# A change to a kernel

A Trainium2 kernel in raw Bass. Each change is traced through the code before it is run; then its result is given, and at the end why.

## The inputs

The reference program's inputs, by name, type and shape:

~~~text
x: float32 [16, 256, 256]
ctx_1024: float32 [16, 256, 256]
mask_BxS2_if1: int32 [16, 256]
L0_attn_w_qkv: float32 [768, 256]
L0_attn_w_proj: float32 [256, 256]
L0_attn_q_norm_w: float32 [16]
L0_attn_k_norm_w: float32 [16]
L0_xattn_Wq: float32 [256, 256]
L0_xattn_Wk: float32 [256, 256]
L0_xattn_Wv: float32 [256, 256]
L0_xattn_Wo: float32 [256, 256]
L0_ffn_routing_token: float32 [256]
L0_ffn_gamma_l: float32 [256]
L0_ffn_w1_l: float32 [128, 256]
L0_ffn_b1_l: float32 [128]
L0_ffn_w2_l: float32 [256, 128]
L0_ffn_b2_l: float32 [256]
L0_ffn_gamma_h: float32 [256]
L0_ffn_w1_h: float32 [1024, 256]
L0_ffn_b1_h: float32 [1024]
L0_ffn_w2_h: float32 [256, 1024]
L0_ffn_b2_h: float32 [256]
~~~

## The kernel

This version passes the check below. Parts that the changes do not touch are left out, as marked.

~~~python
from contextlib import ExitStack
import numpy as np
import concourse.bass as bass
from concourse import mybir
B, T, D, H = 16, 256, 256, 16
HD = D // H
P = 128
TT = T // P
C = D // P
HC = P // HD
TERMS_Q = (0, 0, 0, 1, 1, 2)
TERMS_K = (0, 1, 2, 0, 1, 0)
# ... lines 13 to 17 left out
VW = 32
HG = 4
NG = H // HG
FCH = 9
LIGHT = FCH - 1
BIG = -1e30
NORM_EPS, LN_EPS = 1e-6, 1e-5
def build(nc, io):
    f32, bf16, i32 = mybir.dt.float32, mybir.dt.bfloat16, mybir.dt.int32
    ALU, ACT, AX = mybir.AluOpType, mybir.ActivationFunctionType, mybir.AxisListType
    ctx = ExitStack()
    with ctx:
        def sb(name, shape, dt=f32):
            return ctx.enter_context(nc.sbuf_tensor(name, shape, dt))
        def sem(name):
            return ctx.enter_context(nc.semaphore(name))
        wqk1 = sb("wqk1", [P, C, 2 * D]); wv1 = sb("wv1", [P, C, D]); wo1 = sb("wo1", [P, C, D])
        wq2 = sb("wq2", [P, C, D]); wk2 = sb("wk2", [P, C, D]); wv2 = sb("wv2", [P, C, D])
        wo2 = sb("wo2", [P, C, D])
        w1 = sb("w1", [P, C, FCH * P]); w2 = sb("w2", [P, FCH, D])
        b1 = sb("b1", [P, FCH]); b2 = sb("b2", [P, 2, D]); b2sum = sb("b2sum", [P, D])
        gam = sb("gam", [P, 2, C])
        cs = sb("cs", [P, TT, 2, HD // 2])
# ... lines 41 to 58 stand in the diff
        half_ = sb("half_", [P, TT, 2 * H])
        nat = [None] + [[sb(f"nat{a}{s}", [P, 3, C * T], bf16) for s in "qk"] for a in (1, 2)]
        rest = [None] + [[sb(f"rest{a}{s}", [P, C * T]) for s in "qk"] for a in (1, 2)]
        stk = [None] + [[sb(f"stk{a}{s}", [K_ALL, H, T], bf16) for s in "qk"] for a in (1, 2)]
        va = [None] + [sb(f"va{a}", [P, TT, H, VW]) for a in (1, 2)]
# ... lines 64 to 66 left out
        mp = [None] + [sb(f"mp{a}", [P, TT, 3, H], bf16) for a in (1, 2)]
        mT = [None] + [sb(f"mT{a}", [3 * H, T], bf16) for a in (1, 2)]
        pr = sb("pr", [P, 2 * HG, 3 * P])
        oT = [None] + [sb(f"oT{a}", [P, NG, T]) for a in (1, 2)]
        rden = [None] + [sb(f"rden{a}", [P, TT, H]) for a in (1, 2)]
        on = [None] + [sb(f"on{a}", [P, TT, D]) for a in (1, 2)]
        onT = [None] + [sb(f"onT{a}", [P, C, T]) for a in (1, 2)]
        g = sb("g", [P, FCH, T])
        nd = [None] + [[nc.dram_tensor(f"nd{a}{s}", [3, C, P, T], bf16) for s in "qk"] for a in (1, 2)]
        md = [None] + [nc.dram_tensor(f"md{a}", [3, H * T], bf16) for a in (1, 2)]
        kb = nc.dram_tensor("kb", [B, T], bf16)
# ... lines 78 to 83 stand in the diff
        s_kb = sem("keybias_stored"); s_pool = sem("pool_step")
        s_xT = sem("xT_loaded"); s_ctxT = sem("ctxT_loaded"); s_x0 = sem("x0_loaded")
        s_qk1 = sem("qk1_ready"); s_sq = sem("squares_ready"); s_ss = sem("dve_ss"); s_rr = sem("rr_ready"); s_ms = sem("meansq_ready")
        s_qn = sem("qn_ready"); s_rot = sem("pool_rot"); s_rope = sem("rope_ready")
        s_v = two("v_ready"); s_va = two("va_ready")
        s_nat = two("nat_ready"); s_hi = two("hi_ready"); s_rest = two("dve_rest"); s_mid = two("dve_mid")
# ... lines 90 to 92 left out
        s_st = two("scoresT_ready"); s_exp = two("exp_ready"); s_prob = two("probs_ready")
        s_pv = two("out_ready"); s_oT = two("outT_copied"); s_ott = two("outtok_ready")
        s_rd = two("dve_rden"); s_on = two("on_ready"); s_ont = two("onT_ready"); s_onT = two("onT_copied")
        s_o = [None, sem("proj1_ready"), sem("proj2_ready"), sem("ffn_ready")]
        s_y = [None] + [sem(f"dve_y{a}") for a in (1, 2, 3)]
        s_bn = [None] + [sem(f"dve_bn{a}") for a in (1, 2, 3)]
        s_mv = [None] + [sem(f"dve_mv{a}") for a in (1, 2, 3)]
        s_rs = [None] + [sem(f"dve_rs{a}") for a in (1, 2, 3)]
        s_ve = [None] + [sem(f"var{a}_ready") for a in (1, 2, 3)]
# ... lines 102 to 108 stand in the diff
                return
            eng.wait_ge(s, value)
        def wait_apart(eng, *waits):
            waits = [(s, v if isinstance(v, int) else eng.to_reg(v)) for s, v in waits]
# ... lines 113 to 126 stand in the diff
            def load(dst, src, s):
                sp.dma_start(dst, src).then_inc(s, 16)
            load(maski[:, :], io["mask"], s_kb)
# ... lines 130 to 159 left out
            def maxima(a, b):
                wait_apart(sp, (s_mT[a], b + 1))
                wait_apart(sp, (s_ml[a], 16 * b))
                load(md[a].ap().rearrange("p (h t) -> (p h) t", h=H), mT[a][:, :], s_md[a])
                wait_apart(sp, (s_md[a], 16 * (b + 1)))
                load(stk[a][0][ROW_MAX:ROW_MAX + 3, :, :], md[a].ap().rearrange("p (h t) -> p h t", h=H), s_ml[a])
            def tokens(dram, b):
                return dram[bass.ds(b, 1)].rearrange("o (t p) d -> p (o t) d", p=P)
# ... lines 168 to 196 stand in the diff
                    sp.wait_ge(s_nd[a][s], 16 * B)
                sp.wait_ge(s_md[a], 16 * B)
        @block.tensor
        def _(pe):
            def mm(out, lhsT, rhs, start, stop, check=False):
                return nc.tensor.matmul(out, lhsT, rhs, start=start, stop=stop, skip_group_check=check)
            def tok_proj(out, src, t, w, lo, n):
                for c in range(C):
                    last = mm(out, src[:, c, t * P:(t + 1) * P], w[:, c, lo:lo + n], c == 0, c == C - 1)
                return last
            def dim_proj(out, w, lo, src):
                for c in range(C):
                    last = mm(out, w[:, c, lo:lo + P], src[:, c, :], c == 0, c == C - 1)
                return last
            def four_transposes(k, src):
                for c in range(C):
                    for t in range(TT):
# ... lines 214 to 240 stand in the diff
                    last = dim_proj(bank[2][:, c * T:(c + 1) * T], wq2, c * P, x1T)
                last.then_inc(s_nat[2], 1)
# ... lines 243 to 297 stand in the diff
                        h = HG * gr + j
                        out = bank[OT_BANK][VW * j:VW * (j + 1), :]
                        if key == 0:
                            mm(out[:, 0:T], va[a][:, 0, h, :], pr[:, h % (2 * HG), 0:T], True, False, True)
# ... lines 302 to 327 stand in the diff
                    wait(pe, s_y[3], b)
                if t == 0:
                    pe.wait_ge(s_g, FCH * b + j + 1)
                last = mm(bank[FFN_BANK][:, t * D:(t + 1) * D], g[:, j, t * P:(t + 1) * P], w2[:, j, :],
# ... lines 332 to 435 stand in the diff
                    act.wait_ge(s_x[2], TT * b + t + 1)
                    nc.scalar.activation(sq2[:, t, :], xo[2][:, t, :], ACT.Square,
                                         accum_out=ss2[:, t:t + 1]).then_inc(s_ss2, 1)
# ... lines 439 to 461 stand in the diff
                dve.wait_ge(s_mx[a], H * (b + 1))
                V.tensor_copy(nm[a][:, 0, :], mx[a][:, :, 0])
                V.tensor_tensor(nm[a][:, 1, :], mx[a][:, :, 1], mx[a][:, :, 2], ALU.min).then_inc(s_nm[a], 1)
# ... lines 465 to 470 left out
                V.tensor_copy(mp[a][:, :, 1, :], nr[a][:, :, :]).then_inc(s_nm[a], 1)
                dve.wait_ge(s_nm[a], 4 * b + 4)
                V.tensor_tensor(mp[a][:, :, 2, :], nr[a][:, :, :], mp[a][:, :, 1, :], ALU.subtract).then_inc(s_mp[a], 1)
# ... lines 474 to 480 stand in the diff
                V.tensor_copy(oT[a][:, gr, :], bank[OT_BANK][:, 0:T]).then_inc(s_oT[a], 1)
# ... lines 482 to 488 stand in the diff
                    V.tensor_tensor(on[a][:, t, :].rearrange("p (h d) -> p h d", d=HD), o[:, :, 0:HD],
                                    rden[a][:, t, :].rearrange("p (h o) -> p h o", o=1).to_broadcast([P, H, HD]),
                                    ALU.mult).then_inc(s_on[a], 1)
            def layer_norm(a, b, k, resid):
# ... lines 493 to 502 left out
                dve.wait_ge(s_mv[a], TT * (b + 1))
                wait(dve, s_rs[a], b)
                V.tensor_scalar(ve[a][:, :], mv[a][:, :, 1], LN_EPS, None, ALU.add).then_inc(s_ve[a], 1)
# ... lines 506 to 511 stand in the diff
                    wait(dve, s_out, 16 * b)
                for t in range(TT):
                    V.tensor_scalar(xo[a][:, t, :], y[a][:, t, :], mv[a][:, t, 0:1], rstd[a][:, t:t + 1],
                                    ALU.subtract, ALU.mult).then_inc(s_x[a], 1)
            def scale2(b):
                dve.wait_ge(s_ss2, TT * (b + 1))
                wait(dve, s_sc2, b)
                V.tensor_scalar(ssm[:, :], ss2[:, :], 1e-24, None, ALU.max).then_inc(s_ssm, 1)
                dve.wait_ge(s_sc2, b + 1)
# ... lines 521 to 570 stand in the diff
            V.tensor_scalar(maskf[:, :], maskf[:, :], 0.0, None, ALU.is_equal).then_inc(s_setup, 1)
            dve.wait_ge(s_setup, 2)
# ... lines 573 to 585 left out
            for t in range(TT):
                for s in range(2):
                    for half in range(2):
                        d = slice(half * h2, (half + 1) * h2)
                        V.tensor_tensor(ropeC[:, t, s, d], cs[:, t, 0, :], nw[:, s, d], ALU.mult).then_inc(s_setup, 1)
# ... lines 591 to 597 stand in the diff
            h2 = HD // 2
            def power(out, base, done, ready, b):
                pool.wait_ge(ready, b + 1)
# ... lines 601 to 654 stand in the diff
            G.memset(half_[:, :, :], -0.5)
            G.memset(cmask[:, :, :], 0.0).then_inc(s_pool, 1)
            for a in (1, 2):
                G.memset(va[a][:, :, :, :], 0.0).then_inc(s_pool, 1)
            pool.wait_ge(s_pool, 5)
# ... lines 660 to 673 stand in the diff
    import numpy as _np
    import concourse.bacc as _bacc
# ... lines 676 to 678 left out
    half = HD // 2
# ... lines 680 to 694 left out
    feed, io = {}, {}
# ... lines 696 to 698 left out
        io[name] = nc.dram_tensor(f"in_{name}", value.shape, _mybir.dt.from_np(value.dtype), kind="ExternalInput").ap()
# ... lines 700 to 703 left out
~~~

## The check

Each version is built for the chip and then run in the instruction-level simulator with its race detector on. The run must end, and the outputs must be finite and agree with the reference within bounds. A version can fail by a data race, a semaphore race, a deadlock, NaN or inf, wrong values, a read of memory that it has not written, or a refusal by the build. The simulator fills memory that was never written with NaN and refuses most reads of bytes that still belong to an earlier tile. The race detector takes semaphore waits and drains, with what follows from them, as order. Queue order serves between TensorE's matmuls and transposes, except in the row-tile case below; on another engine it does not order a compute instruction's write after an earlier compute instruction's read, whatever the distance. It also counts as data races, when nothing orders them, two engines on one PSUM bank and 32-partition quadrant, reads included; two matmuls from different row tiles of one tiling mode into one bank and quadrant; and two Pool instructions in which different Q7 cores both read or both write the same 16 partitions, the cores being counted from each operand's start partition. A wait on an engine's compute instruction covers its earlier compute instructions. Most reads of SBUF or PSUM bytes last written under another tensor's name are refused, padding included.

## Change 1, to the kernel above

~~~diff
--- before.py
+++ after.py
@@ -41,18 +41,18 @@
         nw = sb("nw", [P, 2, HD])
         ropeC = sb("ropeC", [P, TT, 2, HD]); ropeS = sb("ropeS", [P, TT, 2, HD])
         idf = sb("idf", [P, P]); idb = sb("idb", [P, P], bf16)
-        cmask = sb("cmask", [P, 3, P], bf16)
+        cmask = sb("cmask", [P, 2, P], bf16)
         maski = sb("maski", [B, T], i32); maskf = sb("maskf", [B, T]); maskb = sb("maskb", [B, T], bf16)
         xT = sb("xT", [P, C, T]); ctxT = sb("ctxT", [P, C, T]); x1T = sb("x1T", [P, C, T])
         xnT = sb("xnT", [P, C, T])
-        x0 = sb("x0", [P, TT, D])
+        x0 = sb("x0", [P, TT, D]); x1c = sb("x1c", [P, TT, D])
         y = [None, sb("y1", [P, TT, D]), sb("y2", [P, TT, D]), sb("y3", [P, TT, D])]
         st = [None] + [sb(f"st{a}", [P, TT, 6]) for a in (1, 2, 3)]
         mv = [None] + [sb(f"mv{a}", [P, TT, 2]) for a in (1, 2, 3)]
         rstd = [None] + [sb(f"rstd{a}", [P, TT]) for a in (1, 2, 3)]
         ve = [None] + [sb(f"ve{a}", [P, TT]) for a in (1, 2, 3)]
         xo = [None, sb("x1", [P, TT, D]), sb("x2", [P, TT, D]), sb("x3", [P, TT, D])]
-        sq = sb("sq", [P, TT, 2 * D]); ss = sb("ss", [P, TT, 2 * H]); rr = sb("rr", [P, TT, 2 * H]); ms = sb("ms", [P, TT, 2 * H])
+        sq = sb("sq", [P, TT, 2 * D]); ss = sb("ss", [P, TT, 2 * H]); rr = sb("rr", [P, TT, 2 * H]); ms = sb("ms", [P, TT, 2 * H]); nt = sb("nt", [P, TT, 2 * H])
         qn = sb("qn", [P, TT, 2 * D]); rot = sb("rot", [P, TT, 2 * D]); qr = sb("qr", [P, TT, 2 * D])
         sq2 = sb("sq2", [P, TT, D]); ss2 = sb("ss2", [P, TT]); xn = sb("xn", [P, TT, D])
         x2b = sb("x2b", [P, TT, D]); rr2 = sb("rr2", [P, TT]); ssm = sb("ssm", [P, TT])
@@ -78,6 +78,8 @@
         bank = [ctx.enter_context(nc.psum_tensor(f"bank{i}", [P, 512], f32)) for i in range(8)]
         bankb = [bk[:, :].bitcast(bf16) for bk in bank]
         FFN_BANK, OT_BANK = 7, 6
+        MAX_BANK, TOK_BANK, DIM_BANK, PROJ_BANK = (None, 5, 3), (None, 2, 4), (None, 2, 2), (None, 6, 3)
+        SPLIT_BANK = (None, (4, 5), (2, 3))
         def two(name):
             return [None, sem(name + "1"), sem(name + "2")]
         s_weights = sem("weights_loaded"); s_const = sem("consts_ready"); s_setup = sem("setup_step")
@@ -102,7 +104,7 @@
         s_x = [None] + [sem(f"x{a}_ready") for a in (1, 2, 3)]
         s_x1t = sem("x1T_ready"); s_x1T = sem("x1T_copied")
         s_ss2 = sem("ss2_ready"); s_sc2 = sem("scale2_ready"); s_ssm = sem("ssm_ready"); s_xn = sem("xn_ready")
-        s_xnt = sem("xnT_ready"); s_xnT = sem("xnT_copied"); s_x2b = sem("x2b_ready")
+        s_xnt = sem("xnT_ready"); s_xnT = sem("xnT_copied"); s_x2b = sem("x2b_ready"); s_x1c = sem("x1c_ready"); s_new = sem("dve_newton")
         s_h = sem("hidden_ready"); s_g = sem("gelu_ready"); s_out = sem("out_stored")
         def wait(eng, s, value):
             if isinstance(value, int) and value <= 0:
@@ -113,14 +115,15 @@
             eng.wait_ge(s_const, 1)
             for s, value in waits:
                 wait(eng, s, value)
-        def iterations(eng, step):
-            step(0, True, False, False)
-            step(1, True, True, False)
-            with eng.Fori(2, B - 1) as i:
-                step(i, True, True, True)
-            step(B - 1, True, True, True)
-            step(B, False, True, True)
-            step(B + 1, False, False, True)
+        def live(b):
+            return not isinstance(b, int) or 0 <= b < B
+        def iterations(step, eng):
+            for i in range(-1, 4):
+                step(i)
+            with eng.Fori(4, B - 1) as i:
+                step(i)
+            for i in range(B - 1, B + 3):
+                step(i)
         block = ctx.enter_context(nc.Block())
         @block.sync
         def _(sp):
@@ -168,29 +171,26 @@
             def dims(dram, b):
                 return dram[bass.ds(b, 1)].rearrange("o (c p) t -> p (o c) t", p=P)
             NSTK = [0, 2 * len(TERMS_Q), 2 * len(TERMS_Q) + 1]
-            def step(i, self_, cross, ffn):
-                if self_:
+            def step(i):
+                if live(i):
                     wait_apart(sp, (s_y[1], i))
                     load(x0[:, :, :], tokens(io["x"], i), s_x0)
-                if cross:
+                    maxima(1, i)
+                if live(i - 1):
                     stacks(2, i - 1)
-                if self_:
-                    stacks(1, i)
-                    if not isinstance(i, int) or i + 1 < B:
-                        wait_apart(sp, (s_v[1], i + 1))
-                        load(xT[:, :, :], dims(io["xT"], i + 1), s_xT)
+                if live(i):
                     wait_apart(sp, (s_v[2], i))
                     load(ctxT[:, :, :], dims(io["ctxT"], i), s_ctxT)
-                if cross:
+                if live(i - 3):
+                    wait_apart(sp, (s_x[3], TT * (i - 2)))
+                    load(tokens(io["out"], i - 3), xo[3][:, :, :], s_out)
+                if live(i - 1):
                     maxima(2, i - 1)
-                if self_:
-                    maxima(1, i)
-                if ffn:
-                    b = i - 2
-                    wait_apart(sp, (s_x[3], TT * (b + 1)))
-                    load(tokens(io["out"], b), xo[3][:, :, :], s_out)
-            load(xT[:, :, :], dims(io["xT"], 0), s_xT)
-            iterations(sp, step)
+                if live(i + 1):
+                    stacks(1, i + 1)
+                if live(i + 2):
+                    wait_apart(sp, (s_v[1], i + 2))
+                    load(xT[:, :, :], dims(io["xT"], i + 2), s_xT)
             sp.wait_ge(s_out, 16 * B)
             for a in (1, 2):
                 for s in range(2):
@@ -214,27 +214,25 @@
                         last = nc.tensor.transpose(bank[k][:, c * T + t * P:c * T + (t + 1) * P],
                                                    src[:, t, c * P:(c + 1) * P], idf[:, :])
                 return last
-            def qkv1(b):
+            def qk1(b):
                 pe.wait_ge(s_xT, 16 * (b + 1))
                 for t in range(TT):
-                    wait(pe, (s_onT[1], s_y[1])[t], b)
-                    tok_proj(bank[t][:, :], xT, t, wqk1, 0, 2 * D).then_inc(s_qk1, 1)
-                wait(pe, s_on[1], TT * b)
-                for t in range(TT):
-                    last = tok_proj(bank[4][:, t * D:(t + 1) * D], xT, t, wv1, 0, D)
+                    tok_proj(bank[(1, 4)[t]][:, :], xT, t, wqk1, 0, 2 * D).then_inc(s_qk1, 1)
+            def v1(b):
+                for t in range(TT):
+                    last = tok_proj(bank[0][:, t * D:(t + 1) * D], xT, t, wv1, 0, D)
                 last.then_inc(s_v[1], 1)
             def transpose_x1(b):
                 pe.wait_ge(s_x[1], TT * (b + 1))
-                four_transposes(5, xo[1]).then_inc(s_x1t, 1)
-            def qkv2(b, self_):
+                four_transposes(6, xo[1]).then_inc(s_x1t, 1)
+            def qkv2(b):
                 pe.wait_ge(s_ctxT, 16 * (b + 1))
+                wait(pe, s_y[2], b)
                 for c in range(C):
                     last = dim_proj(bank[3][:, c * T:(c + 1) * T], wk2, c * P, ctxT)
                 last.then_inc(s_nat[2], 1)
-                if self_:
-                    pe.wait_ge(s_va[1], b + 2)
-                for t in range(TT):
-                    last = tok_proj(bank[4][:, t * D:(t + 1) * D], ctxT, t, wv2, 0, D)
+                for t in range(TT):
+                    last = tok_proj(bank[0][:, t * D:(t + 1) * D], ctxT, t, wv2, 0, D)
                 last.then_inc(s_v[2], 1)
                 pe.wait_ge(s_x1T, b + 1)
                 for c in range(C):
@@ -243,55 +241,55 @@
             def transpose_xn(b):
                 pe.wait_ge(s_xn, TT * (b + 1))
                 four_transposes(5, xn).then_inc(s_xnt, 1)
-            def hidden(b, j, cross):
+            def hidden(b, j):
                 k = 4 + j % 2
                 if j == 0:
                     pe.wait_ge(s_xnT, b + 1)
-                    if cross:
-                        pe.wait_ge(s_va[2], b + 2)
+                    if live(b + 3):
+                        pe.wait_ge(s_qn, TT * (b + 4))
                 elif j >= 2:
                     pe.wait_ge(s_g, FCH * b + j - 1)
                 dim_proj(bank[k][:, 0:T], w1, j * P, xnT).then_inc(s_h, 1)
-            def transpose_qk1(b, cross):
+            def transpose_qk1(b):
                 pe.wait_ge(s_rope, TT * (b + 1))
-                if cross:
-                    pe.wait_ge(s_rest[2], 2 * b)
+                wait(pe, s_g, FCH * (b - 2))
                 for s in range(2):
-                    four_transposes(2 + s, qr[:, :, s * D:(s + 1) * D]).then_inc(s_nat[1], 1)
-            def scores(a, b, h, cross):
+                    four_transposes(4 + s, qr[:, :, s * D:(s + 1) * D]).then_inc(s_nat[1], 1)
+            def scores(a, b, h):
                 if h == 0:
                     pe.wait_ge(s_stk[a], 16 * (12 if a == 1 else 13) * (b + 1))
-                k = h % 2
+                    pe.wait_ge(s_va[a], b + 1)
+                if h == 1 and a == 2 and live(b + 2):
+                    pe.wait_ge(s_qn, TT * (b + 2) + 1)
                 if h >= 2:
                     pe.wait_ge(s_mx[a], H * b + h - 1)
-                elif a == 1 and cross:
-                    pe.wait_ge(s_mx[2], H * b + h - 1)
+                k = h % 2
                 q, kk = stk[a]
-                mm(bank[k][:, 0:3 * P], idb[:, :], cmask[:, :, :], True, False, True)
+                blocks = bank[k][:, 0:3 * P].rearrange("p (k t) -> p k t", k=3)
+                mm(blocks[:, 0:3:2, :], idb[:, :], cmask[:, :, :], True, False, True)
                 mm(bank[k][:, 0:P], q[0:K_MAX, h, 0:P], kk[0:K_MAX, h, 0:P], False, False, True)
                 mm(bank[k][:, P:3 * P], q[0:K_MAX, h, P:T], kk[0:K_MAX, h, :], False, True, True).then_inc(s_s[a], 1)
-            def transpose_max(a, b, cross, ffn):
-                bank_read = [(s_g, FCH * b)] if a == 2 and ffn else [(s_mT[2], b)] if a == 1 and cross else []
-                wait_apart(pe, (s_mp[a], b + 1), *bank_read)
-                for t in range(TT):
-                    last = nc.tensor.transpose(bankb[5][0:3 * H, t * P:(t + 1) * P], mp[a][:, t, :, :], idb[:, :])
+            def transpose_max(a, b):
+                wait_apart(pe, (s_mp[a], b + 1))
+                for t in range(TT):
+                    last = nc.tensor.transpose(bankb[MAX_BANK[a]][0:3 * H, t * P:(t + 1) * P], mp[a][:, t, :, :], idb[:, :])
                 last.then_inc(s_mt[a], 1)
-            def scores_t(a, b, h, cross):
+            def scores_t(a, b, h):
                 if h == 0:
                     pe.wait_ge(s_ml[a], 16 * (b + 1))
+                    if a == 1:
+                        wait(pe, s_rest[2], 2 * b)
                 k = 2 + h % 2
                 if h >= 2:
                     pe.wait_ge(s_exp[a], H * b + h - 1)
-                elif a == 1 and cross:
-                    pe.wait_ge(s_exp[2], H * b + h - 1)
                 q, kk = stk[a]
                 mm(bank[k][:, 0:T], kk[0:K_ALL, h, 0:P], q[0:K_ALL, h, :], True, True)
                 mm(bank[k][:, T:3 * P], kk[0:K_ALL, h, P:T], q[0:K_ALL, h, P:T], True, True).then_inc(s_st[a], 1)
             def values(a, b, gr):
                 pe.wait_ge(s_prob[a], H * b + HG * (gr + 1))
-                if gr == 0:
-                    pe.wait_ge(s_va[a], b + 1)
-                else:
+                if gr == 0 and a == 2 and live(b + 1):
+                    pe.wait_ge(s_y[1], b + 2)
+                if gr > 0:
                     pe.wait_ge(s_oT[a], NG * b + gr)
                 for key in range(2):
                     for j in range(HG):
@@ -302,26 +300,20 @@
                         else:
                             last = mm(out[:, P:T], va[a][:, 1, h, :], pr[:, h % (2 * HG), T:3 * P], False, True, True)
                 last.then_inc(s_pv[a], 1)
-            def out_tokens(a, b, self_, ffn):
+            def out_tokens(a, b):
                 pe.wait_ge(s_oT[a], NG * (b + 1))
-                if a == 2 and ffn:
-                    pe.wait_ge(s_g, FCH * b)
-                if a == 2 and self_:
-                    pe.wait_ge(s_mT[1], b + 2)
                 for t in range(TT):
                     for gr in range(NG):
-                        last = nc.tensor.transpose(bank[4 + t][:, gr * P:(gr + 1) * P],
+                        last = nc.tensor.transpose(bank[TOK_BANK[a] + t][:, gr * P:(gr + 1) * P],
                                                    oT[a][:, gr, t * P:(t + 1) * P], idf[:, :])
                     last.then_inc(s_ott[a], 1)
             def out_dims(a, b):
                 pe.wait_ge(s_on[a], TT * (b + 1))
-                four_transposes(0, on[a]).then_inc(s_ont[a], 1)
-            def out_proj(a, b, cross):
+                four_transposes(DIM_BANK[a], on[a]).then_inc(s_ont[a], 1)
+            def out_proj(a, b):
                 pe.wait_ge(s_onT[a], b + 1)
-                if a == 1 and cross:
-                    pe.wait_ge(s_y[2], b)
-                for t in range(TT):
-                    last = tok_proj(bank[1][:, t * D:(t + 1) * D], onT[a], t, (None, wo1, wo2)[a], 0, D)
+                for t in range(TT):
+                    last = tok_proj(bank[PROJ_BANK[a]][:, t * D:(t + 1) * D], onT[a], t, (None, wo1, wo2)[a], 0, D)
                 last.then_inc(s_o[a], 1)
             def ffn_out(b, t, j):
                 if t == 0 and j == 0:
@@ -332,104 +324,128 @@
                           j == 0, j == FCH - 1)
                 if t == TT - 1 and j == FCH - 1:
                     last.then_inc(s_o[3], 1)
-            def step(i, self_, cross, ffn):
-                if self_:
-                    qkv1(i)
-                if cross:
-                    transpose_x1(i - 1)
-                    qkv2(i - 1, self_)
-                if ffn:
-                    transpose_xn(i - 2)
+            def phase(heads, others):
+                for h in range(H + 1):
+                    for other in others.get(h, []):
+                        other()
+                    if heads and h < H:
+                        heads(h)
+            def step(i):
+                s, c, f, l = i, i - 1, i - 2, i - 3
+                out2 = {2: [lambda: out_tokens(2, f)], 7: [lambda: out_dims(2, f)],
+                        12: [lambda: out_proj(2, f)]} if live(f) else {}
+                phase((lambda h: scores(1, s, h)) if live(s) else None, out2)
+                if live(s):
+                    transpose_max(1, s)
+                if live(c):
+                    transpose_x1(c)
+                    qkv2(c)
+                if live(i + 1):
+                    qk1(i + 1)
+                others = {}
+                for j in range(FCH):
+                    if live(l):
+                        others.setdefault(2 * j if j < 8 else H - 1, []).append(lambda j=j: ffn_out(l, 1, j))
+                if live(f):
+                    others.setdefault(9, []).append(lambda: transpose_xn(f))
+                if live(s):
+                    for gr in range(NG):
+                        others.setdefault(min(HG * gr + HG + 2, H), []).append(lambda gr=gr: values(1, s, gr))
+                phase((lambda h: scores_t(1, s, h)) if live(s) else None, others)
+                others = {}
+                if live(s):
+                    others = {3: [lambda: out_tokens(1, s)], 7: [lambda: out_dims(1, s)],
+                              11: [lambda: out_proj(1, s)]}
+                if live(f):
                     for j in range(FCH):
-                        hidden(i - 2, j, cross)
-                if self_:
-                    transpose_qk1(i, cross)
-                for a, b, on_ in ((2, i - 1, cross), (1, i, self_)):
-                    if on_:
-                        for h in range(H):
-                            scores(a, b, h, cross)
-                        transpose_max(a, b, cross, ffn)
-                shares = [(t, j) for t in range(TT) for j in range(FCH)] if ffn else []
-                for a, b, on_ in ((2, i - 1, cross), (1, i, self_)):
-                    if on_:
-                        for h in range(H):
-                            scores_t(a, b, h, cross)
-                            if shares and h % 2:
-                                ffn_out(i - 2, *shares.pop(0))
-                            if h % HG == 1 and h > HG:
-                                values(a, b, h // HG - 1)
-                        values(a, b, NG - 1)
-                        if shares:
-                            ffn_out(i - 2, *shares.pop(0))
-                        out_tokens(a, b, self_, ffn)
-                        out_dims(a, b)
-                        out_proj(a, b, cross)
-                while shares:
-                    ffn_out(i - 2, *shares.pop(0))
+                        others.setdefault(1 + 3 * j // 2, []).append(lambda j=j: hidden(f, j))
+                phase((lambda h: scores(2, c, h)) if live(c) else None, others)
+                if live(c):
+                    transpose_max(2, c)
+                if live(i + 1):
+                    transpose_qk1(i + 1)
+                    v1(i + 1)
+                others = {}
+                if live(f):
+                    for j in range(FCH):
+                        others.setdefault(0 if j < 5 else 3 * (j - 5) + 1, []).append(lambda j=j: ffn_out(f, 0, j))
+                if live(c):
+                    for gr in range(NG):
+                        others.setdefault(min(HG * gr + HG + 2, H), []).append(lambda gr=gr: values(2, c, gr))
+                phase((lambda h: scores_t(2, c, h)) if live(c) else None, others)
             pe.wait_ge(s_weights, 16 * N_WEIGHTS)
             pe.wait_ge(s_const, 1)
             pe.wait_ge(s_setup, N_SETUP)
-            iterations(pe, step)
+            iterations(step, pe)
         @block.scalar
         def _(act):
             def copy(out, in_):
                 return nc.scalar.activation(out, in_, ACT.Copy)
-            def step(i, self_, cross, ffn):
-                if self_:
-                    b = i
+            def copy_v(a, b):
+                act.wait_ge(s_v[a], b + 1)
+                wait(act, s_pv[a], NG * b)
+                copy(va[a][:, :, :, 0:HD], bank[0][:, :].rearrange("p (t h d) -> p t h d", t=TT, h=H))\
+                    .then_inc(s_va[a], 1)
+            def copy_dims(dst, k):
+                return copy(dst[:, :, :], bank[k][:, :].rearrange("p (c t) -> p c t", c=C))
+            def copy_out(a, b):
+                act.wait_ge(s_ont[a], b + 1)
+                copy_dims(onT[a], DIM_BANK[a]).then_inc(s_onT[a], 1)
+            def exponentials(a, b, h):
+                act.wait_ge(s_st[a], H * b + h + 1)
+                if h >= 2 * HG:
+                    act.wait_ge(s_pv[a], NG * b + h // HG - 1)
+                else:
+                    if a == 1:
+                        wait(act, s_pv[2], NG * (b - 1) - 1 + h // HG)
+                    elif live(b + 1):
+                        act.wait_ge(s_pv[1], NG * (b + 2) - 1 + h // HG)
+                    else:
+                        act.wait_ge(s_pv[2], NG * b - 1 + h // HG)
+                nc.scalar.activation(pr[:, h % (2 * HG), :], bank[2 + h % 2][:, 0:3 * P], ACT.Exp, scale=HD ** -0.5)\
+                    .then_inc(s_exp[a], 1)
+            def step(i):
+                s, c, f = i, i - 1, i - 2
+                if live(f):
+                    copy_out(2, f)
+                if live(c):
+                    act.wait_ge(s_x1t, c + 1)
+                    wait(act, s_nat[2], 2 * c)
+                    copy_dims(x1T, 6).then_inc(s_x1T, 1)
+                    high_part(2, c, 1, 0)
+                    copy_v(2, c)
+                    high_part(2, c, 0, 1)
+                if live(f):
+                    norms(f)
+                if live(i + 1):
+                    b = i + 1
                     for t in range(TT):
                         act.wait_ge(s_qk1, TT * b + t + 1)
                         wait(act, s_ss, TT * b)
-                        nc.scalar.activation(sq[:, t, :], bank[t][:, :], ACT.Square).then_inc(s_sq, 1)
-                    act.wait_ge(s_v[1], b + 1)
-                    wait(act, s_pv[1], NG * b)
-                    copy(va[1][:, :, :, 0:HD], bank[4][:, :].rearrange("p (t h d) -> p t h d", t=TT, h=H))\
-                        .then_inc(s_va[1], 1)
-                if cross:
-                    b = i - 1
-                    act.wait_ge(s_x1t, b + 1)
-                    wait(act, s_nat[2], 2 * b)
-                    copy(x1T[:, :, :], bank[5][:, :].rearrange("p (c t) -> p c t", c=C))\
-                        .then_inc(s_x1T, 1)
-                    high_part(2, b, 1, 0)
-                    act.wait_ge(s_v[2], b + 1)
-                    wait(act, s_pv[2], NG * b)
-                    copy(va[2][:, :, :, 0:HD], bank[4][:, :].rearrange("p (t h d) -> p t h d", t=TT, h=H))\
-                        .then_inc(s_va[2], 1)
-                    high_part(2, b, 0, 1)
-                if ffn:
-                    b = i - 2
-                    act.wait_ge(s_xnt, b + 1)
-                    wait(act, s_h, FCH * b)
-                    copy(xnT[:, :, :], bank[5][:, :].rearrange("p (c t) -> p c t", c=C))\
-                        .then_inc(s_xnT, 1)
-                    for j in range(FCH):
-                        act.wait_ge(s_h, FCH * b + j + 1)
+                        nc.scalar.activation(sq[:, t, :], bank[(1, 4)[t]][:, :], ACT.Square).then_inc(s_sq, 1)
+                for h in range(H):
+                    if h == 11 and live(f):
+                        act.wait_ge(s_xnt, f + 1)
+                        wait(act, s_h, FCH * f)
+                        copy_dims(xnT, 5).then_inc(s_xnT, 1)
+                    if live(s):
+                        exponentials(1, s, h)
+                for j in range(FCH):
+                    if live(f):
+                        act.wait_ge(s_h, FCH * f + j + 1)
                         if j == 0:
-                            wait(act, s_o[3], b)
+                            wait(act, s_o[3], f)
                         nc.scalar.activation(g[:, j, :], bank[4 + j % 2][:, 0:T], ACT.Gelu, bias=b1[:, j:j + 1])\
                             .then_inc(s_g, 1)
-                if self_:
-                    for s in range(2):
-                        high_part(1, i, s, s)
-                for a, b, on_ in ((2, i - 1, cross), (1, i, self_)):
-                    if on_:
-                        for h in range(H):
-                            act.wait_ge(s_st[a], H * b + h + 1)
-                            slot = h % (2 * HG)
-                            if h >= 2 * HG:
-                                act.wait_ge(s_pv[a], NG * b + h // HG - 1)
-                            else:
-                                wait(act, s_pv[3 - a], NG * i - 1 + h // HG)
-                            nc.scalar.activation(pr[:, slot, :], bank[2 + h % 2][:, 0:3 * P], ACT.Exp, scale=HD ** -0.5)\
-                                .then_inc(s_exp[a], 1)
-                            if a == 1 and cross and h == HG + 1:
-                                norms(i - 1)
-                        act.wait_ge(s_ont[a], b + 1)
-                        copy(onT[a][:, :, :], bank[0][:, :].rearrange("p (c t) -> p c t", c=C))\
-                            .then_inc(s_onT[a], 1)
-                        if a == 2 and not self_:
-                            norms(b)
+                    if j == 4 and live(s):
+                        copy_out(1, s)
+                if live(i + 1):
+                    high_part(1, i + 1, 0, 0)
+                    high_part(1, i + 1, 1, 1)
+                    copy_v(1, i + 1)
+                if live(c):
+                    for h in range(H):
+                        exponentials(2, c, h)
             def norms(b):
                 wait(act, s_ssm, b)
                 for t in range(TT):
@@ -439,23 +455,25 @@
             def high_part(a, b, s, nth):
                 act.wait_ge(s_nat[a], 2 * b + nth + 1)
                 wait(act, s_nd[a][s], 16 * b)
-                copy(nat[a][s][:, 0, :], bank[2 + s][:, :]).then_inc(s_hi[a], 1)
+                copy(nat[a][s][:, 0, :], bank[SPLIT_BANK[a][s]][:, :]).then_inc(s_hi[a], 1)
             act.wait_ge(s_weights, 16 * N_WEIGHTS)
-            iterations(act, step)
+            iterations(step, act)
         @block.vector
         def _(dve):
             V = nc.vector
             def split(a, b, s, nth):
                 dve.wait_ge(s_hi[a], 2 * b + nth + 1)
                 n = nat[a][s]
-                V.tensor_tensor(rest[a][s][:, :], bank[2 + s][:, :], n[:, 0, :], ALU.subtract)\
+                V.tensor_tensor(rest[a][s][:, :], bank[SPLIT_BANK[a][s]][:, :], n[:, 0, :], ALU.subtract)\
                     .then_inc(s_rest[a], 1)
                 dve.wait_ge(s_rest[a], 2 * b + nth + 1)
                 V.tensor_copy(n[:, 1, :], rest[a][s][:, :]).then_inc(s_mid[a], 1)
                 dve.wait_ge(s_mid[a], 2 * b + nth + 1)
                 V.tensor_tensor(n[:, 2, :], rest[a][s][:, :], n[:, 1, :], ALU.subtract).then_inc(s_split[a], 1)
-            def maxima(a, b):
+            def maxima(a, b, between):
                 for h in range(H):
+                    if h in between:
+                        between[h]()
                     dve.wait_ge(s_s[a], H * b + h + 1)
                     V.tensor_reduce(mx[a][:, h, :], bank[h % 2][:, 0:3 * P].rearrange("p (k t) -> p k t", k=3),
                                     AX.X, ALU.max, negate=True).then_inc(s_mx[a], 1)
@@ -474,7 +492,7 @@
             def max_t(a, b):
                 dve.wait_ge(s_mt[a], b + 1)
                 wait(dve, s_md[a], 16 * b)
-                V.tensor_copy(mT[a][:, :], bankb[5][0:3 * H, 0:T]).then_inc(s_mT[a], 1)
+                V.tensor_copy(mT[a][:, :], bankb[MAX_BANK[a]][0:3 * H, 0:T]).then_inc(s_mT[a], 1)
             def out_t(a, b, gr):
                 dve.wait_ge(s_pv[a], NG * b + gr + 1)
                 wait(dve, s_ott[a], TT * b)
@@ -482,7 +500,7 @@
             def normalise_heads(a, b):
                 for t in range(TT):
                     dve.wait_ge(s_ott[a], TT * b + t + 1)
-                    o = bank[4 + t][:, :].rearrange("p (h w) -> p h w", w=VW)
+                    o = bank[TOK_BANK[a] + t][:, :].rearrange("p (h w) -> p h w", w=VW)
                     V.reciprocal(rden[a][:, t, :], o[:, :, HD]).then_inc(s_rd[a], 1)
                     dve.wait_ge(s_rd[a], TT * b + t + 1)
                     wait(dve, s_ont[a], b)
@@ -506,6 +524,7 @@
                 dve.wait_ge(s_rs[a], b + 1)
                 if a == 1:
                     wait(dve, s_x1t, b)
+                    wait(dve, s_x1c, b)
                 elif a == 2:
                     wait(dve, s_x2b, b)
                 else:
@@ -521,50 +540,74 @@
                 wait(dve, s_xnt, b)
                 for t in range(TT):
                     V.tensor_scalar(xn[:, t, :], xo[2][:, t, :], rr2[:, t:t + 1], None, ALU.mult).then_inc(s_xn, 1)
-            def step(i, self_, cross, ffn):
-                if self_:
-                    b = i
-                    for t in range(TT):
-                        dve.wait_ge(s_sq, TT * b + t + 1)
-                        V.tensor_reduce(ss[:, t, :], sq[:, t, :].rearrange("p (h d) -> p h d", d=HD), AX.X, ALU.add)\
-                            .then_inc(s_ss, 1)
-                    dve.wait_ge(s_ss, TT * (b + 1))
-                    wait(dve, s_rr, b)
-                    V.tensor_scalar(ms[:, :, :], ss[:, :, :], 1.0 / HD, NORM_EPS, ALU.mult, ALU.add).then_inc(s_ms, 1)
-                    dve.wait_ge(s_rr, b + 1)
-                    for t in range(TT):
-                        wait(dve, s_rope, TT * b)
-                        V.tensor_tensor(qn[:, t, :].rearrange("p (h d) -> p h d", d=HD),
-                                        bank[t][:, :].rearrange("p (h d) -> p h d", d=HD),
-                                        rr[:, t, :].rearrange("p (h o) -> p h o", o=1).to_broadcast([P, 2 * H, HD]),
-                                        ALU.mult).then_inc(s_qn, 1)
-                if cross:
-                    split(2, i - 1, 1, 0)
-                    split(2, i - 1, 0, 1)
-                if self_:
-                    split(1, i, 0, 0)
-                    split(1, i, 1, 1)
-                for a, b, on_ in ((2, i - 1, cross), (1, i, self_)):
-                    if on_:
-                        maxima(a, b)
-                        max_t(a, b)
-                for a, b, on_ in ((2, i - 1, cross), (1, i, self_)):
-                    if on_:
-                        for gr in range(NG):
-                            out_t(a, b, gr)
-                            if a == 1 and cross and gr == 1:
-                                scale2(i - 1)
-                        normalise_heads(a, b)
-                        if a == 1:
-                            dve.wait_ge(s_x0, 16 * (b + 1))
-                            layer_norm(1, b, 1, x0)
-                        else:
-                            layer_norm(2, b, 1, xo[1])
-                            if not self_:
-                                scale2(b)
-                if ffn:
-                    dve.wait_ge(s_x2b, i - 2 + 1)
-                    layer_norm(3, i - 2, FFN_BANK, x2b)
+            def scaled_qk(b):
+                for t in range(TT):
+                    dve.wait_ge(s_sq, TT * b + t + 1)
+                    V.tensor_reduce(ss[:, t, :], sq[:, t, :].rearrange("p (h d) -> p h d", d=HD), AX.X, ALU.add)\
+                        .then_inc(s_ss, 1)
+                dve.wait_ge(s_ss, TT * (b + 1))
+                n = NEWTON * b
+                V.tensor_scalar(ms[:, :, :], ss[:, :, :], 1.0 / HD, NORM_EPS, ALU.mult, ALU.add).then_inc(s_new, 1)
+                dve.wait_ge(s_new, n + 1)
+                V.tensor_scalar(nt[:, :, :].bitcast(i32), ms[:, :, :].bitcast(i32), 1, None, ALU.logical_shift_right)\
+                    .then_inc(s_new, 1)
+                dve.wait_ge(s_new, n + 2)
+                V.tensor_scalar(rr[:, :, :].bitcast(i32), nt[:, :, :].bitcast(i32), -1.0, float(0x5F3759DF),
+                                ALU.mult, ALU.add).then_inc(s_new, 1)
+                for k in range(3):
+                    dve.wait_ge(s_new, n + 3 * k + 3)
+                    V.tensor_tensor(nt[:, :, :], rr[:, :, :], rr[:, :, :], ALU.mult).then_inc(s_new, 1)
+                    dve.wait_ge(s_new, n + 3 * k + 4)
+                    V.scalar_tensor_tensor(out=nt[:, :, :], in0=ms[:, :, :], scalar=-0.5, in1=nt[:, :, :],
+                                           op0=ALU.mult, op1=ALU.mult).then_inc(s_new, 1)
+                    dve.wait_ge(s_new, n + 3 * k + 5)
+                    V.scalar_tensor_tensor(out=rr[:, :, :], in0=nt[:, :, :], scalar=1.5, in1=rr[:, :, :],
+                                           op0=ALU.add, op1=ALU.mult).then_inc(s_new, 1)
+                dve.wait_ge(s_new, n + NEWTON)
+                for t in range(TT):
+                    wait(dve, s_rope, TT * b)
+                    V.tensor_tensor(qn[:, t, :].rearrange("p (h d) -> p h d", d=HD),
+                                    bank[(1, 4)[t]][:, :].rearrange("p (h d) -> p h d", d=HD),
+                                    rr[:, t, :].rearrange("p (h o) -> p h o", o=1).to_broadcast([P, 2 * H, HD]),
+                                    ALU.mult).then_inc(s_qn, 1)
+            def step(i):
+                s, c, f, l = i, i - 1, i - 2, i - 3
+                if live(s):
+                    maxima(1, s, {2: lambda: normalise_heads(2, f)} if live(f) else {})
+                    max_t(1, s)
+                elif live(f):
+                    normalise_heads(2, f)
+                if live(f):
+                    dve.wait_ge(s_x1c, f + 1)
+                    layer_norm(2, f, PROJ_BANK[2], x1c)
+                if live(c):
+                    split(2, c, 1, 0)
+                if live(f):
+                    scale2(f)
+                if live(c):
+                    split(2, c, 0, 1)
+                if live(i + 1):
+                    scaled_qk(i + 1)
+                if live(s):
+                    for gr in range(NG):
+                        out_t(1, s, gr)
+                if live(l):
+                    dve.wait_ge(s_x2b, l + 1)
+                    layer_norm(3, l, FFN_BANK, x2b)
+                if live(c):
+                    maxima(2, c, {3: lambda: normalise_heads(1, s)} if live(s) else {})
+                    max_t(2, c)
+                elif live(s):
+                    normalise_heads(1, s)
+                if live(i + 1):
+                    split(1, i + 1, 0, 0)
+                    split(1, i + 1, 1, 1)
+                if live(s):
+                    dve.wait_ge(s_x0, 16 * (s + 1))
+                    layer_norm(1, s, PROJ_BANK[1], x0)
+                if live(c):
+                    for gr in range(NG):
+                        out_t(2, c, gr)
             dve.wait_ge(s_kb, 16)
             V.tensor_copy(maskf[:, :], maski[:, :]).then_inc(s_setup, 1)
             dve.wait_ge(s_setup, 1)
@@ -591,7 +634,7 @@
                     V.scalar_tensor_tensor(out=ropeS[:, t, s, 0:h2], in0=cs[:, t, 1, :], scalar=-1.0,
                                            in1=nw[:, s, h2:HD], op0=ALU.mult, op1=ALU.mult).then_inc(s_setup, 1)
                     V.tensor_tensor(ropeS[:, t, s, h2:HD], cs[:, t, 1, :], nw[:, s, 0:h2], ALU.mult).then_inc(s_setup, 1)
-            iterations(dve, step)
+            iterations(step, dve)
         @block.gpsimd
         def _(pool):
             G = nc.gpsimd
@@ -601,54 +644,55 @@
                 w = out.shape[-1]
                 G.tensor_tensor(out, base, half_[:, 0, 0:w] if len(out.shape) == 2 else half_[:, :, :], ALU.pow)\
                     .then_inc(done, 1)
-            def step(i, self_, cross, ffn):
-                if self_:
-                    b = i
-                    wait(pool, s_qn, TT * b)
-                    power(rr[:, :, :], ms[:, :, :], s_rr, s_ms, b)
-                    for t in range(TT):
-                        n = TT * b + t
-                        pool.wait_ge(s_qn, n + 1)
-                        wait(pool, s_nat[1], 2 * b)
-                        four = "p (s h f d) -> p s h f d"
-                        qv = qn[:, t, :].rearrange(four, s=2, h=H, f=2)
-                        rv = rot[:, t, :].rearrange(four, s=2, h=H, f=2)
-                        for s in range(2):
-                            G.tensor_tensor(qr[:, t, s * D:(s + 1) * D].rearrange("p (h d) -> p h d", d=HD),
-                                            qn[:, t, s * D:(s + 1) * D].rearrange("p (h d) -> p h d", d=HD),
-                                            ropeC[:, t, s:s + 1, :].to_broadcast([P, H, HD]), ALU.mult)
-                            for half in range(2):
-                                last = G.tensor_tensor(rv[:, s, :, half, :], qv[:, s, :, 1 - half, :],
-                                                       ropeS[:, t, s:s + 1, half * h2:(half + 1) * h2]
-                                                       .to_broadcast([P, H, h2]), ALU.mult)
-                        last.then_inc(s_rot, 1)
-                        pool.wait_ge(s_rot, n + 1)
-                        G.tensor_tensor(qr[:, t, :], qr[:, t, :], rot[:, t, :], ALU.add).then_inc(s_rope, 1)
-                if ffn:
-                    b = i - 2
-                    pool.wait_ge(s_x[2], TT * (b + 1))
-                    wait(pool, s_y[3], b)
+            def rotate(b):
+                for t in range(TT):
+                    n = TT * b + t
+                    pool.wait_ge(s_qn, n + 1)
+                    wait(pool, s_nat[1], 2 * b)
+                    four = "p (s h f d) -> p s h f d"
+                    qv = qn[:, t, :].rearrange(four, s=2, h=H, f=2)
+                    rv = rot[:, t, :].rearrange(four, s=2, h=H, f=2)
+                    for s in range(2):
+                        G.tensor_tensor(qr[:, t, s * D:(s + 1) * D].rearrange("p (h d) -> p h d", d=HD),
+                                        qn[:, t, s * D:(s + 1) * D].rearrange("p (h d) -> p h d", d=HD),
+                                        ropeC[:, t, s:s + 1, :].to_broadcast([P, H, HD]), ALU.mult)
+                        for half in range(2):
+                            last = G.tensor_tensor(rv[:, s, :, half, :], qv[:, s, :, 1 - half, :],
+                                                   ropeS[:, t, s:s + 1, half * h2:(half + 1) * h2]
+                                                   .to_broadcast([P, H, h2]), ALU.mult)
+                    last.then_inc(s_rot, 1)
+                    pool.wait_ge(s_rot, n + 1)
+                    G.tensor_tensor(qr[:, t, :], qr[:, t, :], rot[:, t, :], ALU.add).then_inc(s_rope, 1)
+            def mask_probs(a, b):
+                for h in range(H):
+                    wait_apart(pool, (s_exp[a], H * b + h + 1))
+                    slot = pr[:, h % (2 * HG), :].rearrange("p (k t) -> p k t", t=P)[:, 0:3:2, :]
+                    G.affine_select(out=slot, in_=slot, compare_op=ALU.is_ge, fill=0.0, base=0,
+                                    pattern=[[0, 2], [1, P]], channel_multiplier=-1).then_inc(s_prob[a], 1)
+            def step(i):
+                s, c, f, l = i, i - 1, i - 2, i - 3
+                if live(f):
+                    power(rstd[2][:, :], ve[2][:, :], s_rs[2], s_ve[2], f)
+                    power(rr2[:, :], ssm[:, :], s_sc2, s_ssm, f)
+                if live(c):
+                    wait_apart(pool, (s_x[1], TT * (c + 1)), (s_y[2], c))
+                    G.tensor_copy(x1c[:, :, :], xo[1][:, :, :]).then_inc(s_x1c, 1)
+                if live(s):
+                    mask_probs(1, s)
+                if live(l):
+                    power(rstd[3][:, :], ve[3][:, :], s_rs[3], s_ve[3], l)
+                if live(i + 1):
+                    rotate(i + 1)
+                if live(f):
+                    pool.wait_ge(s_x[2], TT * (f + 1))
+                    wait(pool, s_y[3], f)
                     G.tensor_tensor(x2b[:, :, :], xo[2][:, :, :],
                                     b2sum[:, :].rearrange("p (o d) -> p o d", o=1).to_broadcast([P, TT, D]),
                                     ALU.add).then_inc(s_x2b, 1)
-                for a, b, on_ in ((2, i - 1, cross), (1, i, self_)):
-                    if on_:
-                        for h in range(H):
-                            wait_apart(pool, (s_exp[a], H * b + h + 1))
-                            slot = pr[:, h % (2 * HG), :].rearrange("p (k t) -> p k t", t=P)[:, 0:3:2, :]
-                            G.affine_select(out=slot, in_=slot, compare_op=ALU.is_ge, fill=0.0, base=0,
-                                            pattern=[[0, 2], [1, P]], channel_multiplier=-1).then_inc(s_prob[a], 1)
-                            if a == 1 and cross and h == HG - 1:
-                                power(rstd[2][:, :], ve[2][:, :], s_rs[2], s_ve[2], i - 1)
-                            if a == 1 and cross and h == 3 * HG - 1:
-                                power(rr2[:, :], ssm[:, :], s_sc2, s_ssm, i - 1)
-                        if a == 2 and not self_:
-                            power(rstd[2][:, :], ve[2][:, :], s_rs[2], s_ve[2], i - 1)
-                            power(rr2[:, :], ssm[:, :], s_sc2, s_ssm, i - 1)
-                        if a == 1:
-                            power(rstd[1][:, :], ve[1][:, :], s_rs[1], s_ve[1], i)
-                if ffn:
-                    power(rstd[3][:, :], ve[3][:, :], s_rs[3], s_ve[3], i - 2)
+                if live(s):
+                    power(rstd[1][:, :], ve[1][:, :], s_rs[1], s_ve[1], s)
+                if live(c):
+                    mask_probs(2, c)
             n = 0
             for m in (idf, idb):
                 G.memset(m[:, :], 0.0).then_inc(s_pool, 1)
@@ -660,14 +704,15 @@
             for m in (idf, idb):
                 G.affine_select(out=m[:, :], in_=m[:, :], compare_op=ALU.not_equal, fill=1.0, base=0,
                                 pattern=[[-1, P]], channel_multiplier=1)
-            diag = cmask[:, 0:3:2, :]
+            diag = cmask[:, :, :]
             G.affine_select(out=diag, in_=diag, compare_op=ALU.is_ge, fill=BIG, base=0,
                             pattern=[[0, 2], [-1, P]], channel_multiplier=1)
             for a in (1, 2):
                 last = G.memset(va[a][:, :, :, HD:HD + 1], 1.0)
             last.then_inc(s_const, 1)
             pool.wait_ge(s_setup, N_SETUP)
-            iterations(pool, step)
+            iterations(step, pool)
+NEWTON = 3 + 3 * 3
 N_WEIGHTS = 17
 N_SETUP = 3 + 5 + 4 + 1 + TT * 2 * 4
 def kernel(**inputs):
~~~

### Trace

1. The diff, hunk by hunk.
 - Buffers: `cmask` goes from three blocks to two; `x1c` (2 KiB per partition) and `nt` (256 bytes) are new.
 - PSUM: new bank maps `MAX_BANK`, `TOK_BANK`, `DIM_BANK`, `PROJ_BANK`, `SPLIT_BANK`.
 - Semaphores: `s_x1c` and `s_new` are new.
 - `iterations(step, eng)` replaces the four-argument steps, and `live(b)` is new. It runs -1..3, then `Fori(4, B - 1)`, then 15..18.
 - sync: `step(i)` is rewritten. Two lines after it are removed, `load(xT[:, :, :], dims(io["xT"], 0), s_xT)` and `iterations(sp, step)`.
 - tensor: `qk1` uses banks 1 and 4, the v products use bank 0, the mask matmul writes blocks 0 and 2, and work is placed by `phase`.
 - scalar: `copy_v`, `copy_dims`, `copy_out`, `exponentials`, and a new step order.
 - vector: `scaled_qk` does an inverse square root by Newton steps; heads are normalised inside `maxima`.
 - gpsimd: the power for `rr` is gone, the copy into `x1c` is new, `rotate` and `mask_probs` are split out, and `diag` covers all of `cmask`.
 - Module: `NEWTON = 3 + 3 * 3`, 12.

2. Mask matmul. Does leaving out block 1 leave stale sums there? `mm(blocks[:, 0:3:2, :], idb[:, :], cmask[:, :, :], True, False, True)` has start set and writes columns 0..127 and 256..383. As the Trainium skill's PSUM page states, a first_mm matmul clears the written-bits of the whole 2 KiB bank in the quadrants it writes. The second matmul then adds on 0..127. The third writes 128..383: columns 128..255 have clear bits and are overwritten, 256..383 accumulate. The shapes agree, 2x128 on both sides. That closes it. `cmask` is written by `G.affine_select` on `diag` before `last.then_inc(s_const, 1)`, and the tensor engine waits `s_const`.

3. Newton counts. Increments for batch b from n = 12b: `ms` gives n+1, the shift n+2, the magic subtraction n+3. Trip k gives n+3k+4, n+3k+5, n+3k+6, so k = 2 ends at n+12, which is `dve.wait_ge(s_new, n + NEWTON)`. Each operand is waited for before it is read. Could `rr` be overwritten while an earlier `qn` product still reads it? `dve.wait_ge(s_ss, TT * (b + 1))` waits on reductions issued after those products, and a wait on an engine's compute instruction covers its earlier compute instructions. That closes.

4. Newton values. The Vector engine computes in fp32, so `float(0x5F3759DF)`, about 1.6e9, rounds by at most 64. On a seed with a few percent of error that is nothing, and three Newton trips remove the rest. The shift is a raw-bit operation, which the Trainium skill's page on scalar operands describes as exact. How the builder encodes the immediate 1 does not show in the printed lines. No failure is shown.

5. PSUM banks in `scaled_qk`. The scalar engine squares banks 1 and 4, and the vector engine reads the same banks for `qn`. Both `s_sq` waits (2b+1 and 2b+2) precede the first `qn` read. No collision arises there.

6. The sync engine: who runs `step`? After the change the block defines `dims`, `NSTK` and `def step(i):`, whose last lines are `wait_apart(sp, (s_v[1], i + 2))` and `load(xT[:, :, :], dims(io["xT"], i + 2), s_xT)`. The next line, at the block's own indentation, is `sp.wait_ge(s_out, 16 * B)`. Then come the waits on `s_nd` and `s_md`, and then `@block.tensor`. The call `iterations(sp, step)` is removed and nothing replaces it. The other four engines do have theirs: `iterations(step, pe)`, `iterations(step, act)`, `iterations(step, dve)`, `iterations(step, pool)`.

7. Could the call stand in lines left out? The left-out sync lines, 130 to 159, lie before `def step(i):`, so they cannot call this function. `iterations` itself only calls the `step` it is passed. The lines after the function are all printed. So `step` is defined and never called on sync. The call removed with it was also the only printed load of xT batch 0.

8. The consequence, with numbers. Sync issues its constant loads, then waits for `s_out` to reach 16 * 16 = 256. The only printed increment of `s_out` is the store inside `step`, so it stays at 0.
 - Tensor: past its weights and setup waits, step(-1) has `live(-1)`, `live(-2)` false and `live(0)` true, so it reaches `qk1(0)`, `pe.wait_ge(s_xT, 16)`. `s_xT` is 0 and the printed loads that raise it are never issued.
 - Scalar: step(-1) reaches `act.wait_ge(s_qk1, 1)`, which follows from tensor.
 - Vector: `scaled_qk(0)` waits `dve.wait_ge(s_sq, 1)`, from scalar.
 - Gpsimd: `rotate(0)` waits `pool.wait_ge(s_qn, 1)`, from vector.
 All five engines stop for good.

9. Could something fail before that stop? Before it come only setup and weights, which differ in `cmask` alone. The growth in SBUF is 2 KiB + 256 - 256 bytes per partition, small. In step(-1) no scores, transposes or exponentials are issued, so no new bank sharing is executed. `NEWTON` is a module name bound before `build` is called by `kernel`.

10. Remaining places. Were sync's `step` issued, `live(i + 2)` is true for a loop register, and at i = 14 it would load batch 16 of 16; since the call is absent this line is never emitted. The copy into `x1c` waits `s_x[1]` and `s_y[2]`, while `wait(dve, s_x1c, b)` guards the overwrite of x1. Those are orderly but never reached.

11. Weighing. The missing call is certain on every schedule and is met at the first trip; the out-of-range batch is unreachable. A data race among the new bank assignments would need instructions beyond `qk1(0)`, which never run. The forecast is a hang: tensor waits on `s_xT` and sync on `s_out`, and nothing remaining raises either.

Verdict before the run: it deadlocks (chance of passing: 2 in 100).

### Result

The version deadlocked.

~~~text
DeadlockException: Deadlock detected!
simulate(): machine quiescent with 69 timeline(s) still parked — deadlock:
  core 0 I-2902: parked on SemWait { wait: SyncWait { sync_type: semaphore, id: 108, ant_name: Some("qk1_ready"), wait_mode: sem_ge_imm, wait_value: Some(1), wait_reg: None }, receive_overhead_ns: 8 }
  core 0 I-3975: parked on SemWait { wait: SyncWait { sync_type: semaphore, id: 109, ant_name: Some("squares_ready"), wait_mode: sem_ge_imm, wait_value: Some(1), wait_reg: None }, receive_overhead_ns: 7 }
[cut]
~~~

## Trying a fix

Steps 6 to 8 found it: I-2902 is scalar's wait for `qk1_ready` 1, I-3975 vector's for `squares_ready` 1; the message is cut after them. Repair: issue sync's batch-0 xT load and `step`. Step 10's batch-16 load then becomes live, so unroll `i` = 14.

~~~diff
--- before.py
+++ after.py
@@ -121,7 +121,7 @@
             for i in range(-1, 4):
                 step(i)
-            with eng.Fori(4, B - 1) as i:
+            with eng.Fori(4, B - 2) as i:
                 step(i)
-            for i in range(B - 1, B + 3):
+            for i in range(B - 2, B + 3):
                 step(i)
         block = ctx.enter_context(nc.Block())
@@ -192,4 +192,6 @@
                     wait_apart(sp, (s_v[1], i + 2))
                     load(xT[:, :, :], dims(io["xT"], i + 2), s_xT)
+            load(xT[:, :, :], dims(io["xT"], 0), s_xT)
+            iterations(step, sp)
             sp.wait_ge(s_out, 16 * B)
             for a in (1, 2):
~~~

Batch 0 of xT releases `qk1(0)`, and step(-1) on sync loads batch 1. The loop now ends at `i` = 13, so its largest xT index is 15, and `live(16)` is a plain False at 14. The risk is everything the stall hid: the new bank order, the Newton immediates and the strided mask matmul run for the first time. The printed waits appear to order the banks, but the left-out waits of `stacks` are unseen. Chance of passing: 77 in 100.

The patched version passed the check.

The run confirms the repair: with the batch 0 load and `iterations(step, sp)` issued, the check passes; no chip run was made. The patch cures the fault and adds no wait beyond those already written in `step`. It gives up one trip of the register loop, `i` = 14, now unrolled on all five engines. The new loop bounds were not run apart from the restored call, so the need for them rests on the code.

## Why change 1 failed

A wait can only be met by an increment that some engine issues, and defining `step` issues nothing; this follows from the code and the message. Before the change, sync called `iterations(sp, step)`, and its look-ahead `i + 1` ended at 15 in the loop. The second rule: `live` is true for any register, so the loop's bound must keep `i + 2` below `B`. A chip would hang too: the Trainium skill's page on debugging hangs names unsatisfiable semaphore waits as a cause.

The trace in hindsight. The forecast of a deadlock was right. Steps 6 and 7 decided it: the missing call on sync, with left-out lines ruled out by their place before `def step(i):`. Step 8's chain holds. Step 10 named a second fault, the load of batch 16 at `i` = 14 once sync runs; the patched version avoids it with `Fori(4, B - 2)`. Step 4 left the encoding of the shift immediate open; the patched version keeps those lines, so the simulator accepts them. Step 2's mask matmul and step 10's `x1c` ordering were not reached in the failing run; the patched version keeps both and passes the check.

To carry over. When a rewrite changes the signature of a step function defined once per engine, check that each engine's block still calls it and still issues the loads that stood before that call. With a look-ahead such as `live(i + 2)`, also check the last trip of the register loop, where the guard is always true.
